# A change to a kernel

A Trainium2 kernel in raw Bass. Each change is traced through the code before it is run; then its result is given, and at the end why.

## The inputs

From the reference program:

~~~python
kernel_name = 'mk_seq_postln_d1_jaxref_r8_5db406'
~~~

The reference program's inputs, by name, type and shape:

~~~text
L0_attn_hidden_states: float32 [1, 2048, 128]
L0_attn_Wq: float32 [128, 256]
L0_attn_Wk: float32 [128, 256]
L0_attn_Wv: float32 [128, 1024]
L0_attn_Wo: float32 [1024, 128]
L0_ffn_P_w: float32 [64, 128]
L0_ffn_U1: float32 [12, 64]
L0_ffn_U2: float32 [12, 64]
L0_ffn_U3: float32 [12, 64]
L0_ffn_W1: float32 [12, 128, 128]
L0_ffn_W2: float32 [12, 128, 128]
L0_ffn_b2: float32 [12, 128]
~~~

## The kernel

This version passes the check below. Parts that the changes do not touch are left out, as marked.

~~~python
from contextlib import ExitStack
import numpy as np
import concourse.bass as bass
from concourse import mybir
F32 = mybir.dt.float32
BF16 = mybir.dt.bfloat16
F32R = mybir.dt.float32r
ALU = mybir.AluOpType
ACT = mybir.ActivationFunctionType
AX_X = mybir.AxisListType.X
T, D = 2048, 128
NH, DK, DV = 16, 16, 64
P = 128
NCH = T // P
BODY = 4
NIT = NCH // BODY
PAIR = 2 * P
GRP = 512
NA = DK + 1
NF = NA * (NA + 1) // 2
NX = NF - P
KFW = P + 32
DE = DV + 1
VW = DE + 1
HALVES = (slice(0, P // 2), slice(P // 2, P))
HPG = 4
NG = NH // HPG
HPB = 7
EPS_Z, EPS_LN = 1e-12, 1e-5
NPIECE = 6
Q_PARTS = (0, 1, 0, 2, 0, 1)
K_PARTS = (0, 0, 1, 0, 2, 1)
KS = NPIECE * DK
NE, NR, TOPK = 12, 3, 3
EU = 4
NU = NE // EU
ZW = NE + 5
SENT = 3.0e38
def shape_constants():
# ... lines 40 to 62 left out
    sentinels = np.tile(-SENT / 2.0 ** np.arange(5, dtype=np.float32), (P, NR, 1)).astype(np.float32)
    return c, sentinels
def count(it, k, per, extra):
    return it * (BODY * per) + (k * per + extra)
def row(tile, it, k):
    if isinstance(it, int):
        return tile[:, it * BODY + k]
    return tile[:, bass.ds(it * BODY + k, 1)].squeeze(1)
def columns(tile, it, k):
    if isinstance(it, int):
        return tile[:, (it * BODY + k) * P:(it * BODY + k + 1) * P]
    return tile[:, bass.ds(it * (BODY * P) + k * P, P)]
def block_kernel(nc, x, xT, wqk, wkv, wo, p_w, uT, w1T, w2T, b2, consts, sents, out):
    parts_dram = nc.dram_tensor("qk_parts", [3, 2, NH * DK, T], BF16, kind="Internal").ap()
    with ExitStack() as ctx:
        def sb(name, shape, dt=F32):
            return ctx.enter_context(nc.sbuf_tensor(name, shape, dt))
        def sem(name):
            return ctx.enter_context(nc.semaphore(name))
        bank = [ctx.enter_context(nc.psum_tensor(f"bank{b}", [P, 512], F32)) for b in range(8)]
        state_bank, prep_bank, out_bank = bank[0:3], bank[3:6], bank[6:8]
        x_all = sb("x_all", [P, NCH, D])
        xT_all = sb("xT_all", [D, T])
        wqk_sb = sb("wqk_sb", [D, 2 * NH * DK])
        wkv_sb = sb("wkv_sb", [D, NH * DV + NH * DK])
        wkv_hi, wkv_lo = (sb(f"wkv_{n}", [D, NH * DV + NH * DK], F32R) for n in ("hi", "lo"))
        wo_sb = sb("wo_sb", [P, NH * DV // P, D])
        cst = sb("cst", [P, 3 * P + 36])
# ... lines 91 to 95 left out
        uT_sb = sb("uT_sb", [64, NR * NE])
        route_w = sb("route_w", [D, P])
        b2_sb = sb("b2_sb", [P, D])
        w1_sb = sb("w1_sb", [D, NE * D])
        w2_sb = sb("w2_sb", [D, NE * D])
        sent_sb = sb("sent_sb", [P, NR, 5])
        x1_all = sb("x1_all", [P, NCH, D])
        x1T_all = sb("x1T_all", [D, T])
        z_all = sb("z_all", [P, NCH, NR, NE])
        zm_all = sb("zm_all", [P, NCH, NR, NE])
        zmax_all = sb("zmax_all", [P, NCH, NR])
# ... lines 107 to 134 left out
        x1T = sb("x1T", [D, P])
# ... lines 136 to 138 left out
        with ExitStack() as room:
            def part_tile(name, dt=BF16):
                return room.enter_context(nc.sbuf_tensor(name, [P, 4, GRP], dt))
            hi = [part_tile(f"hi{b}") for b in range(2)]
            mid = [part_tile(f"mid{b}") for b in range(2)]
            low = [part_tile(f"low{b}") for b in range(2)]
            rem = part_tile("rem", F32)
        w1_hi, w1_lo, w2_hi, w2_lo = (sb(n, [D, NE * D], F32R) for n in ("w1_hi", "w1_lo", "w2_hi", "w2_lo"))
        xb = [sb(f"xb{b}", [D, P]) for b in range(BODY)]
        acc1, acc2 = sb("acc1", [P, 2, D]), sb("acc2", [P, 2, D])
        ostats = sb("ostats", [P, 6])
        half1, half2 = sb("half1", [P, 2, D]), sb("half2", [P, 2, D])
        hsum = [sb(f"hsum{b}", [P, D]) for b in range(2)]
        pair1, pair2 = sb("pair1", [P, D]), sb("pair2", [P, D])
        with ExitStack() as room:
            q_st, k_st = ([room.enter_context(nc.sbuf_tensor(f"{n}_st{b}", [KS, NH, PAIR], BF16)) for b in range(2)]
                          for n in "qk")
        prod1, prod2 = sb("prod1", [P, EU, D]), sb("prod2", [P, EU + 1, D])
        rest1, rest2, rest3 = sb("rest1", [P, D]), sb("rest2", [P, D]), sb("rest3", [P, D])
        hh = [sb(f"hh{b}", [P, D]) for b in range(2)]
        hT = sb("hT", [P, P])
        cT = sb("cT", [P, P])
        omv_c = sb("omv_c", [P, 2])
        omv, osd, ors = sb("omv", [P, NCH, 2]), sb("osd", [P, NCH]), sb("ors", [P, NCH])
        in_qk, in_xT, in_kv, in_cst, in_routers, in_x, in_wo, in_ffn, in_b2 = (
            sem(f"loaded_{n}") for n in ("wqk_and_first_x", "xT", "wkv", "consts", "routers", "x", "wo", "experts", "b2"))
        proj_done, hi_ready, rem_ready = sem("proj_done"), sem("hi_ready"), sem("rem_ready")
        mid_ready, low_ready, low_ready_g = sem("mid_ready"), sem("low_ready"), sem("low_ready_gpsimd")
        stored = [[sem(f"parts_stored{b}_{n}") for n in "qk"] for b in range(2)]
# ... lines 168 to 179 left out
        passed, passed_g = sem("passed"), sem("passed_gpsimd")
        x1t_saved, wkv_ready = sem("x1t_saved"), sem("wkv_parts_ready")
        N_INIT_V, N_INIT_G = 4, 7
        SPLIT = (slice(0, NCH - BODY), slice(NCH - BODY, NCH))
        STORED = 3 * 16
        mix_step, sh_ready, ex_ready, mix_ready = (sem(n) for n in ("mix_step", "sh_ready", "ex_ready", "mix_ready"))
        xb_ready, l1_done, l2_done, turned, took = (sem(n) for n in ("xb_ready", "l1_done", "l2_done", "turned", "took"))
        b2_done, mixed1, mixed2, prod1_ready, prod2_ready = (sem(n) for n in ("b2_done", "mixed1", "mixed2", "prod1_ready", "prod2_ready"))
        hsum_ready, h_ready, half1_ready, half2_ready = (sem(n) for n in ("hsum_ready", "h_ready", "half1_ready", "half2_ready"))
        sum_step, rest3_ready, pair2_ready = (sem(n) for n in ("sum_step", "rest3_ready", "pair2_ready"))
        ysum_ready, ovar_ready, osd_ready, ors_ready, oc_ready, ostep = (sem(n) for n in ("ysum_ready", "ovar_ready", "osd_ready", "ors_ready", "oc_ready", "ostep"))
        out_saved = sem("out_saved")
        DVE_E = 2 * EU
        with nc.Block() as block:
            @block.sync
            def _(sp):
                sp.dma_start(wqk_sb[:], wqk).then_inc(in_qk, 16)
                sp.dma_start(xT_all[:, 0:GRP], xT[:, 0:GRP]).then_inc(in_qk, 16)
                sp.dma_start(xT_all[:, GRP:T], xT[:, GRP:T]).then_inc(in_xT, 16)
                sp.dma_start(cst[:], consts).then_inc(in_cst, 16)
                sp.dma_start(wkv_sb[:], wkv).then_inc(in_kv, 16)
                sp.dma_start(pw_sb[:], p_w).then_inc(in_routers, 16)
                sp.dma_start(uT_sb[:], uT).then_inc(in_routers, 16)
                sp.dma_start(sent_sb[:], sents).then_inc(in_routers, 16)
                def store_parts(g):
                    for which in range(2):
# ... lines 206 to 228 left out
                for b in range(2):
                    for which in range(2):
                        sp.wait_ge(stored[b][which], STORED * 3)
                sp.dma_start(w1_sb[:], w1T).then_inc(in_ffn, 16)
                sp.dma_start(w2_sb[:], w2T).then_inc(in_ffn, 16)
                with sp.Fori(0, NIT - 1) as it:
                    for b in range(2):
                        sp.wait_ge(s_done, count(it, 2 * b + 2, NG, 0))
                        load_pair(b, it * 2 + (2 + b))
                for g in range(NIT):
                    sp.wait_ge(oc_ready, BODY * (g + 1))
                    sp.dma_start(out[g * BODY * P:(g + 1) * BODY * P, :].rearrange("(c p) d -> p c d", p=P),
                                 x1_all[:, g * BODY:(g + 1) * BODY, :]).then_inc(out_saved, 16)
                sp.wait_ge(out_saved, 16 * NIT)
            @block.tensor
            def _(pe):
# ... lines 245 to 359 left out
                def turn_y(it, k, u):
                    ob = out_bank[(9 * k + 4 + u) % 2]
                    pe.wait_ge(yn_ready, count(it, k, NG, 4 if u else 3))
                    for j in range(4):
                        y2 = yn[:].rearrange("p h e -> p (h e)")
                        mm = nc.tensor.transpose(ob[:, j * P:(j + 1) * P], y2[:, (4 * u + j) * P:(4 * u + j + 1) * P], ident)
                    mm.then_inc(yt_done, 1)
# ... lines 367 to 374 left out
                def turn_x1(it, k):
                    ob = out_bank[(9 * k + 7) % 2]
                    pe.wait_ge(x1_ready, count(it, k, 1, 1))
                    nc.tensor.transpose(ob[:, 0:P], x1c[:], ident).then_inc(x1t_done, 1)
# ... lines 379 to 382 left out
                def chunk(it, k):
                    n = k + 1
                    for g in range(NG):
                        attend(it, k, g)
                        prep_group(it, n, g)
                    grow_state(it, k, 0)
                    prep_rest(it, n)
                    prep_scores(it, n, 0)
                    prep_scores(it, n, 1)
                    turn_y(it, k, 0)
                    turn_y(it, k, 1)
                    grow_state(it, k, 1)
                    grow_state(it, k, 2)
                    prep_scores(it, n, 2)
                    project_y(it, k)
                    prep_scores(it, n, 3)
                    grow_rest(it, k)
                    prep_kv(it, n, 0)
                    prep_kv(it, n, 1)
                    turn_x1(it, k)
                    prep_kv(it, n, 2)
                    route(it, k)
# ... lines 405 to 414 left out
                        chunk(it, k)
                for k in range(BODY - 1):
                    chunk(NIT - 1, k)
                def first(it, k, units):
                    pe.wait_ge(xb_ready, count(it, k, 2, 1))
                    for u in units:
                        if u == 2:
                            pe.wait_ge(prod1_ready, count(it, k, 1, 1))
                        else:
                            pe.wait_ge(mixed1, count(it, k, DVE_E, EU * (u + 1)))
                        nc.tensor.matmul(bank[u][:], xb[k % BODY][:], w1_sb[:, u * 512:(u + 1) * 512],
                                         start=True, stop=True).then_inc(l1_done, 1)
                def turn(it, k):
                    pe.wait_ge(took, count(it, k, 2, 2))
                    pe.wait_ge(h_ready, count(it, k, 1, 1))
                    pe.wait_ge(xb_ready, count(it, k, 2, 2))
                    nc.tensor.transpose(bank[6][:, 0:P], hh[k % 2][:], ident)
                    nc.tensor.transpose(bank[6][:, P:2 * P], cw[k % BODY][:], ident).then_inc(turned, 1)
                def second(it, k):
                    pe.wait_ge(took, count(it, k, 2, 4))
                    pe.wait_ge(prod2_ready, count(it, k, 1, 1))
                    nc.tensor.matmul(bank[7][:, 0:D], cT[:], b2_sb[:], start=True, stop=True)
                    for u in (2, 0, 1):
                        if u < 2:
                            pe.wait_ge(mixed2, count(it, k, DVE_E, EU * (u + 1)))
                        nc.tensor.matmul(bank[3 + u][:], hT[:], w2_sb[:, u * 512:(u + 1) * 512],
                                         start=True, stop=True).then_inc(l2_done, 1)
                def step_behind(it, k, left):
                    if left >= 2:
                        first(it, k + 2, (2, 0))
# ... lines 445 to 453 left out
                turn_y(*last, 0)
                turn_y(*last, 1)
                project_y(*last)
                pe.wait_ge(in_ffn, 32)
                first(0, 0, (2, 0, 1))
                turn_x1(*last)
                first(0, 1, (2, 0))
# ... lines 461 to 472 left out
            def _(act):
                def part(t, dst, src, ready):
                    nc.scalar.activation(dst[:, t, :], src, ACT.Copy).then_inc(ready, 1)
# ... lines 476 to 496 left out
                def load_table(function):
                    nc.scalar.activation(table_probe[:], one_col, function)
                def query_squares(it, k, g):
                    act.wait_ge(qf_done, count(it, k, NG, g + 1))
                    nc.scalar.activation(qf[:, HPG * g:HPG * g + HPG, :], prep_bank[g % 3][:].rearrange("p (h n) -> p h n", h=HPG),
                                         ACT.Square, bias=main_bias).then_inc(qf_ready, 1)
# ... lines 503 to 535 left out
                    nc.scalar.activation(sd[:], mv[:, 1:2], ACT.Sqrt, bias=eps_col).then_inc(sd_ready, 1)
                def take_turned_x1(it, k):
                    act.wait_ge(x1t_done, count(it, k, 1, 1))
                    act.wait_ge(x1t_saved, count(it, k, 1, 1))
                    nc.scalar.activation(x1T[:], out_bank[(9 * k + 7) % 2][:, 0:P], ACT.Copy).then_inc(x1t_ready, 1)
                def routing_exp(half):
                    act.wait_ge(sh_ready, half + 1)
                    e = ex[:, SPLIT[half]].rearrange("p c r e -> p (c r e)")
                    nc.scalar.activation(e, e, ACT.Exp).then_inc(ex_ready, 1)
                def chunk(it, k, routing=False):
                    n = k + 1
                    query_squares(it, n, 0)
                    if routing:
                        routing_exp(0)
                    for g in range(1, NG):
                        query_squares(it, n, g)
                    take_state(it, k, 0)
                    rest_squares(it, n)
                    score_squares(it, n, 0)
                    take_turned_y(it, k, 0)
                    take_turned_y(it, k, 1)
                    score_squares(it, n, 1)
                    take_state(it, k, 1)
                    score_squares(it, n, 2)
                    score_squares(it, n, 3)
                    deviation(it, k)
                    take_state(it, k, 2)
                    take_turned_x1(it, k)
                    take_values(it, n, 0)
                    take_values(it, n, 1)
# ... lines 566 to 575 left out
                        chunk(it, k)
                load_table(ACT.Sqrt)
                for k in range(BODY - 1):
                    chunk(NIT - 1, k, routing=(k == 2))
                act.sem_inc(took, 2)
                act.sem_inc(prod1_ready, 1)
                act.sem_inc(prod2_ready, 1)
                def weigh(it, k, r, b, dst):
                    for j in range(EU):
                        e = (r * NE) + 2 * EU + j
                        last = nc.scalar.activation(dst[:, j, :], bank[b][:, j * D:(j + 1) * D], ACT.Copy,
                                                    scale=cw[k % BODY][:, e:e + 1])
                    return last
                def hidden_products(it, k):
                    act.wait_ge(xb_ready, count(it, k, 2, 2))
                    act.wait_ge(l1_done, count(it, k, NU, 1))
                    act.wait_ge(half1_ready, count(it, k, 1, 1))
                    weigh(it, k, 0, 2, prod1).then_inc(prod1_ready, 1)
                def output_products(it, k):
                    act.wait_ge(l2_done, count(it, k, NU, 1))
                    act.wait_ge(rest3_ready, count(it, k, 1, 1))
                    nc.scalar.activation(prod2[:, EU, :], bank[7][:, 0:D], ACT.Copy)
                    weigh(it, k, 1, 5, prod2).then_inc(prod2_ready, 1)
                def gelu(it, k):
                    act.wait_ge(hsum_ready, count(it, k, 1, 1))
                    nc.scalar.activation(hh[k % 2][:], hsum[k % 2][:], ACT.Gelu).then_inc(h_ready, 1)
                def take(it, k):
                    act.wait_ge(turned, count(it, k, 1, 1))
                    nc.scalar.activation(hT[:], bank[6][:, 0:P], ACT.Copy).then_inc(took, 1)
                    nc.scalar.activation(cT[:], bank[6][:, P:2 * P], ACT.Copy).then_inc(took, 1)
                def deviations(half):
                    c = SPLIT[half]
                    act.wait_ge(ovar_ready, c.stop)
                    nc.scalar.activation(osd[:, c], omv[:, c, 1], ACT.Sqrt, bias=eps_col).then_inc(osd_ready, 1)
                def expert_chunk(it, k, left):
                    output_products(it, k)
                    if left >= 1:
                        gelu(it, k + 1)
                        take(it, k + 1)
                    if left >= 2:
                        hidden_products(it, k + 2)
                last = (NIT - 1, BODY - 1)
                take_turned_y(*last, 0)
                take_turned_y(*last, 1)
                deviation(*last)
                hidden_products(0, 0)
                take_turned_x1(*last)
                hidden_products(0, 1)
                gelu(0, 0)
                take(0, 0)
                routing_exp(1)
                with act.Fori(0, NIT - 1) as it:
# ... lines 628 to 636 left out
            def _(dve):
# ... lines 638 to 664 left out
                PER = 17
                at_chunk = [0, 0, 0]
                def step(ins):
                    it, k, done = at_chunk
                    ins.then_inc(dve_step, 1)
                    at_chunk[2] = done + 1
                    dve.wait_ge(dve_step, count(it, k, PER, done + 1))
                def normalize(it, k, g):
                    ob = out_bank[(9 * k + g) % 2][:, 0:HPG * DE].rearrange("p (h e) -> p h e", e=DE)
                    heads = slice(HPG * g, HPG * g + HPG)
                    dve.wait_ge(y_done, count(it, k, NG, g + 1))
                    step(nc.vector.tensor_scalar(den[:, heads], ob[:, :, DV], 2 * EPS_Z, None, ALU.add))
                    step(nc.vector.reciprocal(rden[:, heads], den[:, heads]))
                    nc.vector.tensor_tensor(yn[:, heads, :], ob[:, :, 0:DV],
                                            rden[:, heads].unsqueeze(2).broadcast_to([P, HPG, DV]),
                                            ALU.mult).then_inc(yn_ready, 1)
                def mask_scores(it, k, g):
                    heads = slice(HPG * g, HPG * g + HPG)
                    dve.wait_ge(sq_ready, count(it, k, NG, g + 1))
                    nc.vector.scalar_tensor_tensor(out=at[:, heads, :], in0=sq[:, heads, :], scalar=1.0,
                                                   in1=mask.unsqueeze(1).broadcast_to([P, HPG, P]),
                                                   op0=ALU.add, op1=ALU.mult).then_inc(at_ready, 1)
# ... lines 687 to 734 left out
                def link(ins):
                    done[0] += 1
                    ins.then_inc(mix_step, 1)
                    dve.wait_ge(mix_step, done[0])
# ... lines 739 to 745 left out
                def routing_weights(half):
# ... lines 747 to 750 left out
                    link(nc.vector.reduce_sum(total, mix, AX_X))
                    link(nc.vector.reciprocal(inverse, total))
                    nc.vector.tensor_tensor(mix, mix, inverse.unsqueeze(2).broadcast_to([P, mix.shape[1], NE]), ALU.mult).then_inc(mix_ready, 1)
                def chunk(it, k, between=None):
                    n = k + 1
                    at_chunk[:] = [it, k, 0]
                    normalize(it, k, 0)
                    normalize(it, k, 1)
                    key_diagonal(it, k)
                    normalize(it, k, 2)
                    normalize(it, k, 3)
                    if between:
                        between(0)
                    mask_scores(it, n, 0)
                    mask_scores(it, n, 1)
                    add_residual(it, k)
                    norm(it, k)
                    mask_scores(it, n, 2)
                    mask_scores(it, n, 3)
                    take_keys(it, n)
                    take_routes(it, k)
                    choose(it, k)
                    assert at_chunk[2] == PER
# ... lines 774 to 777 left out
                    for k in range(BODY):
                        chunk(it, k)
                for k in range(BODY - 1):
                    chunk(NIT - 1, k, between=(None, routing_shift, routing_weights)[k])
                dve.sem_inc(mixed1, DVE_E)
                dve.sem_inc(mixed2, DVE_E)
                dve.sem_inc(ysum_ready, 1)
                def mixture(it, k, r, banks, done_sem, acc, mixed, seed=None):
                    dve.wait_ge(xb_ready, count(it, k, 2, 2))
                    for e in range(DVE_E):
                        if e % EU == 0:
                            dve.wait_ge(done_sem, count(it, k, NU, e // EU + 2))
                        src = banks[e // EU][:, (e % EU) * D:(e % EU + 1) * D]
                        a, w = acc[:, e % 2, :], cw[k % BODY][:, r * NE + e:r * NE + e + 1]
                        if e >= 2:
                            dve.wait_ge(mixed, count(it, k, DVE_E, DVE_E + e - 1))
                            ins = nc.vector.scalar_tensor_tensor(out=a, in0=src, scalar=w, in1=a, op0=ALU.mult, op1=ALU.add)
                        elif e == 0 and seed is not None:
                            ins = nc.vector.scalar_tensor_tensor(out=a, in0=src, scalar=w, in1=seed, op0=ALU.mult, op1=ALU.add)
                        else:
                            ins = nc.vector.tensor_scalar(a, src, w, None, ALU.mult)
                        ins.then_inc(mixed, 1)
                def hidden(it, k, first=False):
                    if not first or k:
                        dve.wait_ge(hsum_ready, count(it, k, 1, 0))
                    mixture(it, k, 0, bank[0:2], l1_done, acc1, mixed1)
                def output_mixture(it, k):
                    mixture(it, k, 1, bank[3:5], l2_done, acc2, mixed2, seed=row(x1_all, it, k))
                    dve.wait_ge(mixed2, count(it, k, DVE_E, 2 * DVE_E))
                    nc.vector.tensor_tensor(pair2[:], acc2[:, 0, :], acc2[:, 1, :], ALU.add).then_inc(pair2_ready, 1)
                def output_sum(it, k):
                    dve.wait_ge(pair2_ready, count(it, k, 1, 1))
                    dve.wait_ge(rest3_ready, count(it, k, 1, 2))
                    dve.sem_inc(passed, 1)
                    nc.vector.tensor_tensor(row(x1_all, it, k), pair2[:], rest3[:], ALU.add).then_inc(ysum_ready, 1)
                    dve.wait_ge(ysum_ready, count(it, k, 1, 2))
                    dve.sem_inc(passed, 1)
                    nc.vector.bn_stats(ostats[:], row(x1_all, it, k)).then_inc(ostep, 1)
# ... lines 816 to 855 left out
            def _(pool):
# ... lines 857 to 865 left out
                nc.gpsimd.memset(v1[:, :, DV], 1.0).then_inc(init_g, 1)
                pool.sem_inc(kp_ready, 1)
                pool.sem_inc(x1_saved, 1)
                pool.sem_inc(x1t_saved, 1)
                pool.wait_ge(init_g, N_INIT_G)
                pool.dma_start(b2_sb[2 * NE:3 * NE, :], b2).then_inc(in_b2, 16)
                pool.sem_inc(low_ready_g, 2)
                with pool.Fori(0, T // GRP // 2) as gg:
# ... lines 874 to 892 left out
                def keep_x1(it, k):
                    pool.wait_ge(x1_ready, count(it, k, 1, 1))
                    nc.gpsimd.tensor_copy(row(x1_all, it, k), x1c[:]).then_inc(x1_saved, 1)
                    pool.wait_ge(x1t_ready, count(it, k, 1, 2))
                    nc.gpsimd.tensor_copy(columns(x1T_all, it, k), x1T[:]).then_inc(x1t_saved, 1)
                pool.wait_ge(in_kv, 16)
                nc.gpsimd.tensor_copy(wkv_hi[:], wkv_sb[:]).then_inc(wkv_ready, 1)
                pool.wait_ge(wkv_ready, 1)
                nc.gpsimd.tensor_tensor(wkv_lo[:], wkv_sb[:], wkv_hi[:], ALU.subtract).then_inc(wkv_ready, 1)
                pool.wait_ge(in_qk, 32)
                pool.wait_ge(in_xT, 16)
                take_x(0, 0, first=True)
                pool.wait_ge(init_v, 3)
# ... lines 906 to 913 left out
                    keep_x1(NIT - 1, k)
                    key_products(NIT - 1, k + 1)
                pool.sem_inc(half1_ready, 1)
                pool.sem_inc(rest3_ready, 1)
                at_chunk = [0, 0, 0]
                def step(ins):
                    it, k, n = at_chunk
                    ins.then_inc(sum_step, 1)
                    at_chunk[2] = n + 1
                    pool.wait_ge(sum_step, BEFORE + count(it, k, PER, n + 1) if it is not None else n + 1)
                PER, BEFORE = 4, 4
                def stage(it, k, first=False):
                    if first:
                        pool.wait_ge(x1t_saved, NCH)
                        pool.wait_ge(mix_ready, 1)
                    else:
                        pool.wait_ge(mixed2, count(it, k, DVE_E, -2 * DVE_E))
                        pool.wait_ge(prod2_ready, count(it, k, 1, -2))
                        pool.sem_inc(passed_g, 1)
                    nc.gpsimd.tensor_copy(xb[k % BODY][:], columns(x1T_all, it, k)).then_inc(xb_ready, 1)
                    nc.gpsimd.tensor_copy(cw[k % BODY][:, 0:NR * NE], row(mix_all, it, k).rearrange("p r e -> p (r e)"))\
                      .then_inc(xb_ready, 1)
                def hidden_sum(it, k, first=False):
                    pool.wait_ge(prod1_ready, count(it, k, 1, 2))
                    step(nc.gpsimd.tensor_tensor(half1[:], prod1[:, 0:2, :], prod1[:, 2:4, :], ALU.add))
                    nc.gpsimd.tensor_tensor(rest1[:], half1[:, 0, :], half1[:, 1, :], ALU.add).then_inc(half1_ready, 1)
                    pool.wait_ge(mixed1, count(it, k, DVE_E, 2 * DVE_E))
                    step(nc.gpsimd.tensor_tensor(pair1[:], acc1[:, 0, :], acc1[:, 1, :], ALU.add))
                    pool.wait_ge(half1_ready, count(it, k, 1, 2))
                    if not first:
                        pool.wait_ge(h_ready, count(it, k, 1, -1))
                    nc.gpsimd.tensor_tensor(hsum[k % 2][:], pair1[:], rest1[:], ALU.add).then_inc(hsum_ready, 1)
                def output_rest(it, k):
                    pool.wait_ge(prod2_ready, count(it, k, 1, 2))
                    step(nc.gpsimd.tensor_tensor(half2[:], prod2[:, 0:2, :], prod2[:, 2:4, :], ALU.add))
                    step(nc.gpsimd.tensor_tensor(rest2[:], half2[:, 0, :], half2[:, 1, :], ALU.add))
                    pool.wait_ge(ysum_ready, count(it, k, 1, 1))
                    nc.gpsimd.tensor_tensor(rest3[:], rest2[:], prod2[:, EU, :], ALU.add).then_inc(rest3_ready, 1)
                pool.wait_ge(in_ffn, 32)
                pool.wait_ge(s_done, NG * NCH)
                for k in range(2):
                    stage(0, k, first=True)
                at_chunk[:] = [None, 0, 0]
                hidden_sum(0, 0, first=True)
                keep_x1(NIT - 1, BODY - 1)
                stage(0, 2, first=True)
                hidden_sum(0, 1, first=True)
                stage(0, 3, first=True)
                pool.wait_ge(x1t_saved, NCH + 1)
                pool.wait_ge(mix_ready, 2)
                with pool.Fori(0, NIT - 1) as it:
                    for k in range(BODY):
                        at_chunk[:] = [it, k, 0]
                        output_rest(it, k)
                        hidden_sum(it, k + 2)
                        stage(it, k + BODY)
                        assert at_chunk[2] == PER
                for k in range(BODY):
                    at_chunk[:] = [NIT - 1, k, 0 if k < BODY - 1 else -2]
                    output_rest(NIT - 1, k)
                    if k + 2 < BODY:
                        hidden_sum(NIT - 1, k + 2)
def kernel(**inputs):
    import concourse.bacc as bacc
    from concourse.bass_utils import run_bass_kernel_spmd
    a = {n.removeprefix("L0_"): np.asarray(v) for n, v in inputs.items()}
    x = np.ascontiguousarray(a["attn_hidden_states"].reshape(T, D))
    consts, sents = shape_constants()
# ... lines 982 to 996 left out
    handles = [nc.dram_tensor(n, list(v.shape), F32, kind="ExternalInput").ap() for n, v in arrays.items()]
    out = nc.dram_tensor("out", [T, D], F32, kind="ExternalOutput").ap()
# ... lines 999 to 1002 left out
~~~

## The check

Each version is built for the chip and then run in the instruction-level simulator with its race detector on. The run must end, and the outputs must be finite and agree with the reference within bounds. A version can fail by a data race, a semaphore race, a deadlock, NaN or inf, wrong values, a read of memory that it has not written, or a refusal by the build. The simulator fills memory that was never written with NaN and refuses most reads of bytes that still belong to an earlier tile.

## Change 1, to the kernel above

~~~diff
--- before.py
+++ after.py
@@ -84,7 +84,8 @@
         x_all = sb("x_all", [P, NCH, D])
         xT_all = sb("xT_all", [D, T])
         wqk_sb = sb("wqk_sb", [D, 2 * NH * DK])
-        wkv_sb = sb("wkv_sb", [D, NH * DV + NH * DK])
+        w_raw = sb("w_raw", [D, NE * D])
+        wkv_sb = w_raw[:, 0:NH * DV + NH * DK]
         wkv_hi, wkv_lo = (sb(f"wkv_{n}", [D, NH * DV + NH * DK], F32R) for n in ("hi", "lo"))
         wo_sb = sb("wo_sb", [P, NH * DV // P, D])
         cst = sb("cst", [P, 3 * P + 36])
@@ -96,8 +97,6 @@
         uT_sb = sb("uT_sb", [64, NR * NE])
         route_w = sb("route_w", [D, P])
         b2_sb = sb("b2_sb", [P, D])
-        w1_sb = sb("w1_sb", [D, NE * D])
-        w2_sb = sb("w2_sb", [D, NE * D])
         sent_sb = sb("sent_sb", [P, NR, 5])
         x1_all = sb("x1_all", [P, NCH, D])
         x1T_all = sb("x1T_all", [D, T])
@@ -145,6 +144,7 @@
             rem = part_tile("rem", F32)
         w1_hi, w1_lo, w2_hi, w2_lo = (sb(n, [D, NE * D], F32R) for n in ("w1_hi", "w1_lo", "w2_hi", "w2_lo"))
         xb = [sb(f"xb{b}", [D, P]) for b in range(BODY)]
+        xb_hi, xb_lo = ([sb(f"xb_{n}{b}", [D, P], F32R) for b in range(2)] for n in ("hi", "lo"))
         acc1, acc2 = sb("acc1", [P, 2, D]), sb("acc2", [P, 2, D])
         ostats = sb("ostats", [P, 6])
         half1, half2 = sb("half1", [P, 2, D]), sb("half2", [P, 2, D])
@@ -153,15 +153,17 @@
         with ExitStack() as room:
             q_st, k_st = ([room.enter_context(nc.sbuf_tensor(f"{n}_st{b}", [KS, NH, PAIR], BF16)) for b in range(2)]
                           for n in "qk")
-        prod1, prod2 = sb("prod1", [P, EU, D]), sb("prod2", [P, EU + 1, D])
-        rest1, rest2, rest3 = sb("rest1", [P, D]), sb("rest2", [P, D]), sb("rest3", [P, D])
+        prod1, prod2 = sb("prod1", [P, EU, D]), sb("prod2", [P, EU, D])
+        rest1, rest2 = sb("rest1", [P, D]), sb("rest2", [P, D])
         hh = [sb(f"hh{b}", [P, D]) for b in range(2)]
+        c3b2 = sb("c3b2", [P, D])
         hT = sb("hT", [P, P])
+        hT_hi, hT_lo = sb("hT_hi", [P, P], F32R), sb("hT_lo", [P, P], F32R)
         cT = sb("cT", [P, P])
         omv_c = sb("omv_c", [P, 2])
         omv, osd, ors = sb("omv", [P, NCH, 2]), sb("osd", [P, NCH]), sb("ors", [P, NCH])
-        in_qk, in_xT, in_kv, in_cst, in_routers, in_x, in_wo, in_ffn, in_b2 = (
-            sem(f"loaded_{n}") for n in ("wqk_and_first_x", "xT", "wkv", "consts", "routers", "x", "wo", "experts", "b2"))
+        in_qk, in_xT, in_kv, in_cst, in_routers, in_x, in_wo, in_w1, in_w2, in_b2 = (
+            sem(f"loaded_{n}") for n in ("wqk_and_first_x", "xT", "wkv", "consts", "routers", "x", "wo", "w1", "w2", "b2"))
         proj_done, hi_ready, rem_ready = sem("proj_done"), sem("hi_ready"), sem("rem_ready")
         mid_ready, low_ready, low_ready_g = sem("mid_ready"), sem("low_ready"), sem("low_ready_gpsimd")
         stored = [[sem(f"parts_stored{b}_{n}") for n in "qk"] for b in range(2)]
@@ -183,10 +185,14 @@
         SPLIT = (slice(0, NCH - BODY), slice(NCH - BODY, NCH))
         STORED = 3 * 16
         mix_step, sh_ready, ex_ready, mix_ready = (sem(n) for n in ("mix_step", "sh_ready", "ex_ready", "mix_ready"))
-        xb_ready, l1_done, l2_done, turned, took = (sem(n) for n in ("xb_ready", "l1_done", "l2_done", "turned", "took"))
+        cw_ready, l1_done, l2_done, turned, took = (sem(n) for n in ("cw_ready", "l1_done", "l2_done", "turned", "took"))
+        xb_loaded = [sem(f"xb_loaded{b}") for b in range(BODY)]
+        b2_ready = sem("b2_ready")
+        xhi_ready, xlo_ready = sem("x1T_hi_ready"), sem("x1T_lo_ready")
+        w_hi_ready, w_lo_ready, hlo_ready = sem("w_hi_ready"), sem("w_lo_ready"), sem("hidden_lo_ready")
         b2_done, mixed1, mixed2, prod1_ready, prod2_ready = (sem(n) for n in ("b2_done", "mixed1", "mixed2", "prod1_ready", "prod2_ready"))
         hsum_ready, h_ready, half1_ready, half2_ready = (sem(n) for n in ("hsum_ready", "h_ready", "half1_ready", "half2_ready"))
-        sum_step, rest3_ready, pair2_ready = (sem(n) for n in ("sum_step", "rest3_ready", "pair2_ready"))
+        sum_step, rest2_ready, pair2_ready = (sem(n) for n in ("sum_step", "rest2_ready", "pair2_ready"))
         ysum_ready, ovar_ready, osd_ready, ors_ready, oc_ready, ostep = (sem(n) for n in ("ysum_ready", "ovar_ready", "osd_ready", "ors_ready", "oc_ready", "ostep"))
         out_saved = sem("out_saved")
         DVE_E = 2 * EU
@@ -197,7 +203,7 @@
                 sp.dma_start(xT_all[:, 0:GRP], xT[:, 0:GRP]).then_inc(in_qk, 16)
                 sp.dma_start(xT_all[:, GRP:T], xT[:, GRP:T]).then_inc(in_xT, 16)
                 sp.dma_start(cst[:], consts).then_inc(in_cst, 16)
-                sp.dma_start(wkv_sb[:], wkv).then_inc(in_kv, 16)
+                sp.dma_start(wkv_sb, wkv).then_inc(in_kv, 16)
                 sp.dma_start(pw_sb[:], p_w).then_inc(in_routers, 16)
                 sp.dma_start(uT_sb[:], uT).then_inc(in_routers, 16)
                 sp.dma_start(sent_sb[:], sents).then_inc(in_routers, 16)
@@ -229,12 +235,24 @@
                 for b in range(2):
                     for which in range(2):
                         sp.wait_ge(stored[b][which], STORED * 3)
-                sp.dma_start(w1_sb[:], w1T).then_inc(in_ffn, 16)
-                sp.dma_start(w2_sb[:], w2T).then_inc(in_ffn, 16)
+                sp.wait_ge(wkv_ready, 2)
+                sp.dma_start(w_raw[:], w1T).then_inc(in_w1, 16)
                 with sp.Fori(0, NIT - 1) as it:
                     for b in range(2):
                         sp.wait_ge(s_done, count(it, 2 * b + 2, NG, 0))
                         load_pair(b, it * 2 + (2 + b))
+                def stage(it, k):
+                    sp.dma_start(xb[k % BODY][:], columns(x1T_all, it, k)).then_inc(xb_loaded[k % BODY], 16)
+                sp.wait_ge(w_lo_ready, 1)
+                sp.dma_start(w_raw[:], w2T).then_inc(in_w2, 16)
+                sp.wait_ge(x1t_saved, BODY + 1)
+                for k in range(BODY):
+                    stage(0, k)
+                sp.wait_ge(x1t_saved, NCH + 1)
+                with sp.Fori(0, NIT - 1) as it:
+                    for k in range(BODY):
+                        sp.wait_ge(xlo_ready, count(it, k, 1, 1))
+                        stage(it, k + BODY)
                 for g in range(NIT):
                     sp.wait_ge(oc_ready, BODY * (g + 1))
                     sp.dma_start(out[g * BODY * P:(g + 1) * BODY * P, :].rearrange("(c p) d -> p c d", p=P),
@@ -415,30 +433,36 @@
                         chunk(it, k)
                 for k in range(BODY - 1):
                     chunk(NIT - 1, k)
+                def in_parts(dst, hi, lo, w_hi, w_lo, u):
+                    cols = slice(u * EU * D, (u + 1) * EU * D)
+                    nc.tensor.matmul(dst[:], hi[:], w_hi[:, cols], start=True, stop=False)
+                    nc.tensor.matmul(dst[:], hi[:], w_lo[:, cols], start=False, stop=False)
+                    return nc.tensor.matmul(dst[:], lo[:], w_hi[:, cols], start=False, stop=True)
                 def first(it, k, units):
-                    pe.wait_ge(xb_ready, count(it, k, 2, 1))
+                    pe.wait_ge(xhi_ready, count(it, k, 1, 1))
+                    pe.wait_ge(xlo_ready, count(it, k, 1, 1))
                     for u in units:
                         if u == 2:
                             pe.wait_ge(prod1_ready, count(it, k, 1, 1))
                         else:
                             pe.wait_ge(mixed1, count(it, k, DVE_E, EU * (u + 1)))
-                        nc.tensor.matmul(bank[u][:], xb[k % BODY][:], w1_sb[:, u * 512:(u + 1) * 512],
-                                         start=True, stop=True).then_inc(l1_done, 1)
+                        in_parts(bank[u], xb_hi[k % 2], xb_lo[k % 2], w1_hi, w1_lo, u).then_inc(l1_done, 1)
                 def turn(it, k):
-                    pe.wait_ge(took, count(it, k, 2, 2))
+                    pe.wait_ge(took, count(it, k, 3, 3))
                     pe.wait_ge(h_ready, count(it, k, 1, 1))
-                    pe.wait_ge(xb_ready, count(it, k, 2, 2))
+                    pe.wait_ge(cw_ready, count(it, k, 1, 1))
                     nc.tensor.transpose(bank[6][:, 0:P], hh[k % 2][:], ident)
                     nc.tensor.transpose(bank[6][:, P:2 * P], cw[k % BODY][:], ident).then_inc(turned, 1)
                 def second(it, k):
-                    pe.wait_ge(took, count(it, k, 2, 4))
+                    pe.wait_ge(took, count(it, k, 3, 6))
                     pe.wait_ge(prod2_ready, count(it, k, 1, 1))
-                    nc.tensor.matmul(bank[7][:, 0:D], cT[:], b2_sb[:], start=True, stop=True)
+                    pe.wait_ge(mixed2, count(it, k, DVE_E, 2))
+                    pe.wait_ge(hlo_ready, count(it, k, 1, 1))
+                    nc.tensor.matmul(bank[7][:, 0:D], cT[:], b2_sb[:], start=True, stop=True).then_inc(b2_done, 1)
                     for u in (2, 0, 1):
                         if u < 2:
                             pe.wait_ge(mixed2, count(it, k, DVE_E, EU * (u + 1)))
-                        nc.tensor.matmul(bank[3 + u][:], hT[:], w2_sb[:, u * 512:(u + 1) * 512],
-                                         start=True, stop=True).then_inc(l2_done, 1)
+                        in_parts(bank[3 + u], hT_hi, hT_lo, w2_hi, w2_lo, u).then_inc(l2_done, 1)
                 def step_behind(it, k, left):
                     if left >= 2:
                         first(it, k + 2, (2, 0))
@@ -454,7 +478,8 @@
                 turn_y(*last, 0)
                 turn_y(*last, 1)
                 project_y(*last)
-                pe.wait_ge(in_ffn, 32)
+                pe.wait_ge(w_hi_ready, 2)
+                pe.wait_ge(w_lo_ready, 2)
                 first(0, 0, (2, 0, 1))
                 turn_x1(*last)
                 first(0, 1, (2, 0))
@@ -542,12 +567,21 @@
                     act.wait_ge(sh_ready, half + 1)
                     e = ex[:, SPLIT[half]].rearrange("p c r e -> p (c r e)")
                     nc.scalar.activation(e, e, ACT.Exp).then_inc(ex_ready, 1)
-                def chunk(it, k, routing=False):
+                def expert_weights_high(dst, loaded, piece):
+                    if piece == 0:
+                        act.wait_ge(loaded, 16)
+                    cols = slice(piece * EU * D, (piece + 1) * EU * D)
+                    cast = nc.scalar.activation(dst[:, cols], w_raw[:, cols], ACT.Copy)
+                    if piece == NU - 1:
+                        cast.then_inc(w_hi_ready, 1)
+                def chunk(it, k, routing=False, weights=None):
                     n = k + 1
                     query_squares(it, n, 0)
                     if routing:
                         routing_exp(0)
                     for g in range(1, NG):
+                        if weights:
+                            expert_weights_high(*weights, g - 1)
                         query_squares(it, n, g)
                     take_state(it, k, 0)
                     rest_squares(it, n)
@@ -576,8 +610,8 @@
                         chunk(it, k)
                 load_table(ACT.Sqrt)
                 for k in range(BODY - 1):
-                    chunk(NIT - 1, k, routing=(k == 2))
-                act.sem_inc(took, 2)
+                    chunk(NIT - 1, k, routing=(k == 1), weights=((w1_hi, in_w1), None, (w2_hi, in_w2))[k])
+                act.sem_inc(took, 3)
                 act.sem_inc(prod1_ready, 1)
                 act.sem_inc(prod2_ready, 1)
                 def weigh(it, k, r, b, dst):
@@ -587,26 +621,33 @@
                                                     scale=cw[k % BODY][:, e:e + 1])
                     return last
                 def hidden_products(it, k):
-                    act.wait_ge(xb_ready, count(it, k, 2, 2))
+                    act.wait_ge(cw_ready, count(it, k, 1, 1))
                     act.wait_ge(l1_done, count(it, k, NU, 1))
                     act.wait_ge(half1_ready, count(it, k, 1, 1))
                     weigh(it, k, 0, 2, prod1).then_inc(prod1_ready, 1)
                 def output_products(it, k):
+                    act.wait_ge(b2_done, count(it, k, 1, 1))
+                    nc.scalar.activation(c3b2[:], bank[7][:, 0:D], ACT.Copy).then_inc(b2_ready, 1)
                     act.wait_ge(l2_done, count(it, k, NU, 1))
-                    act.wait_ge(rest3_ready, count(it, k, 1, 1))
-                    nc.scalar.activation(prod2[:, EU, :], bank[7][:, 0:D], ACT.Copy)
+                    act.wait_ge(rest2_ready, count(it, k, 1, 1))
                     weigh(it, k, 1, 5, prod2).then_inc(prod2_ready, 1)
                 def gelu(it, k):
                     act.wait_ge(hsum_ready, count(it, k, 1, 1))
                     nc.scalar.activation(hh[k % 2][:], hsum[k % 2][:], ACT.Gelu).then_inc(h_ready, 1)
                 def take(it, k):
                     act.wait_ge(turned, count(it, k, 1, 1))
+                    nc.scalar.activation(hT_hi[:], bank[6][:, 0:P], ACT.Copy).then_inc(took, 1)
                     nc.scalar.activation(hT[:], bank[6][:, 0:P], ACT.Copy).then_inc(took, 1)
                     nc.scalar.activation(cT[:], bank[6][:, P:2 * P], ACT.Copy).then_inc(took, 1)
                 def deviations(half):
                     c = SPLIT[half]
                     act.wait_ge(ovar_ready, c.stop)
                     nc.scalar.activation(osd[:, c], omv[:, c, 1], ACT.Sqrt, bias=eps_col).then_inc(osd_ready, 1)
+                def x1_high(it, k, earlier=True):
+                    act.wait_ge(xb_loaded[k % BODY], (it + (k // BODY + 1)) * 16)
+                    if earlier:
+                        act.wait_ge(l1_done, count(it, k, NU, -NU))
+                    nc.scalar.activation(xb_hi[k % 2][:], xb[k % BODY][:], ACT.Copy).then_inc(xhi_ready, 1)
                 def expert_chunk(it, k, left):
                     output_products(it, k)
                     if left >= 1:
@@ -614,6 +655,10 @@
                         take(it, k + 1)
                     if left >= 2:
                         hidden_products(it, k + 2)
+                    if left >= 3:
+                        x1_high(it, k + 3)
+                x1_high(0, 0, earlier=False)
+                x1_high(0, 1, earlier=False)
                 last = (NIT - 1, BODY - 1)
                 take_turned_y(*last, 0)
                 take_turned_y(*last, 1)
@@ -621,6 +666,7 @@
                 hidden_products(0, 0)
                 take_turned_x1(*last)
                 hidden_products(0, 1)
+                x1_high(0, 2)
                 gelu(0, 0)
                 take(0, 0)
                 routing_exp(1)
@@ -751,6 +797,9 @@
                     link(nc.vector.reduce_sum(total, mix, AX_X))
                     link(nc.vector.reciprocal(inverse, total))
                     nc.vector.tensor_tensor(mix, mix, inverse.unsqueeze(2).broadcast_to([P, mix.shape[1], NE]), ALU.mult).then_inc(mix_ready, 1)
+                def expert_weights_low(hi, lo, n):
+                    dve.wait_ge(w_hi_ready, n)
+                    nc.vector.tensor_tensor(lo[:], w_raw[:], hi[:], ALU.subtract).then_inc(w_lo_ready, 1)
                 def chunk(it, k, between=None):
                     n = k + 1
                     at_chunk[:] = [it, k, 0]
@@ -760,7 +809,7 @@
                     normalize(it, k, 2)
                     normalize(it, k, 3)
                     if between:
-                        between(0)
+                        between()
                     mask_scores(it, n, 0)
                     mask_scores(it, n, 1)
                     add_residual(it, k)
@@ -778,12 +827,14 @@
                     for k in range(BODY):
                         chunk(it, k)
                 for k in range(BODY - 1):
-                    chunk(NIT - 1, k, between=(None, routing_shift, routing_weights)[k])
+                    chunk(NIT - 1, k, between=(lambda: (routing_shift(0), expert_weights_low(w1_hi, w1_lo, 1)),
+                                               lambda: routing_weights(0),
+                                               lambda: expert_weights_low(w2_hi, w2_lo, 2))[k])
                 dve.sem_inc(mixed1, DVE_E)
                 dve.sem_inc(mixed2, DVE_E)
                 dve.sem_inc(ysum_ready, 1)
-                def mixture(it, k, r, banks, done_sem, acc, mixed, seed=None):
-                    dve.wait_ge(xb_ready, count(it, k, 2, 2))
+                def mixture(it, k, r, banks, done_sem, acc, mixed, seeds=(None, None)):
+                    dve.wait_ge(cw_ready, count(it, k, 1, 1))
                     for e in range(DVE_E):
                         if e % EU == 0:
                             dve.wait_ge(done_sem, count(it, k, NU, e // EU + 2))
@@ -792,8 +843,8 @@
                         if e >= 2:
                             dve.wait_ge(mixed, count(it, k, DVE_E, DVE_E + e - 1))
                             ins = nc.vector.scalar_tensor_tensor(out=a, in0=src, scalar=w, in1=a, op0=ALU.mult, op1=ALU.add)
-                        elif e == 0 and seed is not None:
-                            ins = nc.vector.scalar_tensor_tensor(out=a, in0=src, scalar=w, in1=seed, op0=ALU.mult, op1=ALU.add)
+                        elif seeds[e] is not None:
+                            ins = nc.vector.scalar_tensor_tensor(out=a, in0=src, scalar=w, in1=seeds[e], op0=ALU.mult, op1=ALU.add)
                         else:
                             ins = nc.vector.tensor_scalar(a, src, w, None, ALU.mult)
                         ins.then_inc(mixed, 1)
@@ -802,14 +853,15 @@
                         dve.wait_ge(hsum_ready, count(it, k, 1, 0))
                     mixture(it, k, 0, bank[0:2], l1_done, acc1, mixed1)
                 def output_mixture(it, k):
-                    mixture(it, k, 1, bank[3:5], l2_done, acc2, mixed2, seed=row(x1_all, it, k))
+                    dve.wait_ge(b2_ready, count(it, k, 1, 1))
+                    mixture(it, k, 1, bank[3:5], l2_done, acc2, mixed2, seeds=(row(x1_all, it, k), c3b2[:]))
                     dve.wait_ge(mixed2, count(it, k, DVE_E, 2 * DVE_E))
                     nc.vector.tensor_tensor(pair2[:], acc2[:, 0, :], acc2[:, 1, :], ALU.add).then_inc(pair2_ready, 1)
                 def output_sum(it, k):
                     dve.wait_ge(pair2_ready, count(it, k, 1, 1))
-                    dve.wait_ge(rest3_ready, count(it, k, 1, 2))
+                    dve.wait_ge(rest2_ready, count(it, k, 1, 2))
                     dve.sem_inc(passed, 1)
-                    nc.vector.tensor_tensor(row(x1_all, it, k), pair2[:], rest3[:], ALU.add).then_inc(ysum_ready, 1)
+                    nc.vector.tensor_tensor(row(x1_all, it, k), pair2[:], rest2[:], ALU.add).then_inc(ysum_ready, 1)
                     dve.wait_ge(ysum_ready, count(it, k, 1, 2))
                     dve.sem_inc(passed, 1)
                     nc.vector.bn_stats(ostats[:], row(x1_all, it, k)).then_inc(ostep, 1)
@@ -896,9 +948,9 @@
                     pool.wait_ge(x1t_ready, count(it, k, 1, 2))
                     nc.gpsimd.tensor_copy(columns(x1T_all, it, k), x1T[:]).then_inc(x1t_saved, 1)
                 pool.wait_ge(in_kv, 16)
-                nc.gpsimd.tensor_copy(wkv_hi[:], wkv_sb[:]).then_inc(wkv_ready, 1)
+                nc.gpsimd.tensor_copy(wkv_hi[:], wkv_sb).then_inc(wkv_ready, 1)
                 pool.wait_ge(wkv_ready, 1)
-                nc.gpsimd.tensor_tensor(wkv_lo[:], wkv_sb[:], wkv_hi[:], ALU.subtract).then_inc(wkv_ready, 1)
+                nc.gpsimd.tensor_tensor(wkv_lo[:], wkv_sb, wkv_hi[:], ALU.subtract).then_inc(wkv_ready, 1)
                 pool.wait_ge(in_qk, 32)
                 pool.wait_ge(in_xT, 16)
                 take_x(0, 0, first=True)
@@ -914,25 +966,29 @@
                     keep_x1(NIT - 1, k)
                     key_products(NIT - 1, k + 1)
                 pool.sem_inc(half1_ready, 1)
-                pool.sem_inc(rest3_ready, 1)
+                pool.sem_inc(rest2_ready, 1)
                 at_chunk = [0, 0, 0]
                 def step(ins):
                     it, k, n = at_chunk
                     ins.then_inc(sum_step, 1)
                     at_chunk[2] = n + 1
                     pool.wait_ge(sum_step, BEFORE + count(it, k, PER, n + 1) if it is not None else n + 1)
-                PER, BEFORE = 4, 4
+                PER, BEFORE = 3, 4
+                def hidden_low(it, k):
+                    pool.wait_ge(took, count(it, k, 3, 5))
+                    pool.wait_ge(l2_done, count(it, k, NU, 0))
+                    nc.gpsimd.tensor_tensor(hT_lo[:], hT[:], hT_hi[:], ALU.subtract).then_inc(hlo_ready, 1)
+                def x1_low(it, k):
+                    pool.wait_ge(xhi_ready, count(it, k, 1, 1))
+                    nc.gpsimd.tensor_tensor(xb_lo[k % 2][:], xb[k % BODY][:], xb_hi[k % 2][:], ALU.subtract).then_inc(xlo_ready, 1)
                 def stage(it, k, first=False):
                     if first:
-                        pool.wait_ge(x1t_saved, NCH)
                         pool.wait_ge(mix_ready, 1)
                     else:
                         pool.wait_ge(mixed2, count(it, k, DVE_E, -2 * DVE_E))
                         pool.wait_ge(prod2_ready, count(it, k, 1, -2))
-                        pool.sem_inc(passed_g, 1)
-                    nc.gpsimd.tensor_copy(xb[k % BODY][:], columns(x1T_all, it, k)).then_inc(xb_ready, 1)
                     nc.gpsimd.tensor_copy(cw[k % BODY][:, 0:NR * NE], row(mix_all, it, k).rearrange("p r e -> p (r e)"))\
-                      .then_inc(xb_ready, 1)
+                      .then_inc(cw_ready, 1)
                 def hidden_sum(it, k, first=False):
                     pool.wait_ge(prod1_ready, count(it, k, 1, 2))
                     step(nc.gpsimd.tensor_tensor(half1[:], prod1[:, 0:2, :], prod1[:, 2:4, :], ALU.add))
@@ -946,33 +1002,39 @@
                 def output_rest(it, k):
                     pool.wait_ge(prod2_ready, count(it, k, 1, 2))
                     step(nc.gpsimd.tensor_tensor(half2[:], prod2[:, 0:2, :], prod2[:, 2:4, :], ALU.add))
-                    step(nc.gpsimd.tensor_tensor(rest2[:], half2[:, 0, :], half2[:, 1, :], ALU.add))
                     pool.wait_ge(ysum_ready, count(it, k, 1, 1))
-                    nc.gpsimd.tensor_tensor(rest3[:], rest2[:], prod2[:, EU, :], ALU.add).then_inc(rest3_ready, 1)
-                pool.wait_ge(in_ffn, 32)
+                    nc.gpsimd.tensor_tensor(rest2[:], half2[:, 0, :], half2[:, 1, :], ALU.add).then_inc(rest2_ready, 1)
+                pool.wait_ge(in_w1, 16)
                 pool.wait_ge(s_done, NG * NCH)
-                for k in range(2):
+                for k in range(BODY):
                     stage(0, k, first=True)
+                x1_low(0, 0)
+                x1_low(0, 1)
                 at_chunk[:] = [None, 0, 0]
                 hidden_sum(0, 0, first=True)
                 keep_x1(NIT - 1, BODY - 1)
-                stage(0, 2, first=True)
+                x1_low(0, 2)
+                hidden_low(0, 0)
                 hidden_sum(0, 1, first=True)
-                stage(0, 3, first=True)
-                pool.wait_ge(x1t_saved, NCH + 1)
                 pool.wait_ge(mix_ready, 2)
                 with pool.Fori(0, NIT - 1) as it:
                     for k in range(BODY):
                         at_chunk[:] = [it, k, 0]
                         output_rest(it, k)
+                        hidden_low(it, k + 1)
                         hidden_sum(it, k + 2)
+                        x1_low(it, k + 3)
                         stage(it, k + BODY)
                         assert at_chunk[2] == PER
                 for k in range(BODY):
                     at_chunk[:] = [NIT - 1, k, 0 if k < BODY - 1 else -2]
                     output_rest(NIT - 1, k)
+                    if k + 1 < BODY:
+                        hidden_low(NIT - 1, k + 1)
                     if k + 2 < BODY:
                         hidden_sum(NIT - 1, k + 2)
+                    if k + 3 < BODY:
+                        x1_low(NIT - 1, k + 3)
 def kernel(**inputs):
     import concourse.bacc as bacc
     from concourse.bass_utils import run_bass_kernel_spmd
~~~

### Trace

1. Hunks in order.
 - SBUF: `w_raw` [128,1536] replaces `wkv_sb`, `w1_sb` and `w2_sb`. New: `xb_hi`/`xb_lo` (2 slots each), `c3b2`, `hT_hi`, `hT_lo`. `rest3` and the fifth slice of `prod2` go.
 - Semaphores: `in_w1`, `in_w2`, `cw_ready`, `xb_loaded[4]`, `b2_ready`, `xhi_ready`, `xlo_ready`, `w_hi_ready`, `w_lo_ready`, `hlo_ready`, `rest2_ready`.
 - SP: loads w1 and w2 in turn into `w_raw`, and stages `xb` by DMA.
 - PE: three F32R matmuls per unit; `b2_done` added; `took` becomes three per chunk.
 - ACT: weight casts, `hT_hi`, `x1_high`, `c3b2`; routing exp one chunk earlier.
 - DVE: low weight parts, two seeds.
 - Pool: `hidden_low`, `x1_low`, shorter `output_rest` and `stage`, PER 3.

2. `w_raw` lifetimes. Does w1 land on wkv data still being read? wkv takes 1024+256=1280 of 1536 columns. Pool's hi copy and subtraction each add one to `wkv_ready`; SP waits for 2. w2 is issued after `w_lo_ready` 1, which DVE raises after `w_hi_ready` 1. That increment sits on ACT's third cast; the Trainium skill (PSUM page) calls ScalarE's queue strict FIFO, and pieces 0 and 1 run ahead of piece 2. All w1 readers are therefore finished.

3. Weight-phase deadlock? ACT chunk (3,0) casts before query groups 1..3, waiting on `in_w1` only. SP's pair loop last waits for `s_done` (8+4)*4=48, reached after chunk 11. DVE chunk (3,0) runs all four `normalize` calls before waiting for `w_hi_ready` 1, so the output banks are freed for `attend`. ACT chunk (3,2) needs w2, SP needs DVE's chunk (3,0), and DVE's chunk (3,2) needs ACT's cast. The chain only runs forward.

4. Routing moved earlier. `routing_shift(0)` at k=0 covers chunks 0..11, whose `choose` precedes it in DVE order. ACT's exp at k=1 needs `sh_ready` 1 from k=0; `routing_weights(0)` at DVE k=1 follows that exp, itself behind only query group 0. The bodies of shift and choose are partly left out. The call order, and so the `mix_step` order, is unchanged.

5. Aliasing through the closed `room` blocks. Part tiles take 6*4096+8192=32768 bytes. The four weight parts take the first 24576, then `xb` 2048, `xb_hi/lo` 2048, then acc and half tiles. Are the old tiles finished? SP waits for every `stored` count before w1. `w1_hi` follows `in_w1`, `xb` follows in SP order, `xb_hi` follows `xb_loaded`, Pool waits for `in_w1`, and DVE's acc writes follow `cw_ready`. Over `q_st`, the tiles `prod1`, `hh`, `hT*`, `c3b2`, `cT` are written only after `l1_done`, `turned` or `b2_done`, which PE raises behind its score matmuls. SBUF use shrinks overall.

6. `xb` by DMA. SP waits for `x1t_saved` 5: one initial increment plus chunks 0..3. Before the loop it waits for 17, all 16 chunks. Stage(it,k+4) waits for `xlo_ready` 4it+k+1, and that subtraction follows `x1_high` on the same slot. For it=1,k=1, chunk 8's `x1_high(it,4)` waits for (1+2)*16=48: the third load of slot 0. The last, chunk 15, waits for (3+1)*16=64: the fourth load of slot 3. Only one load per `xb_loaded` semaphore is in flight, so partial counts cannot mix. The largest source column is 2*512+7*128+128=2048, in bounds.

7. `xb_hi`/`xb_lo` slot reuse. `x1_high` for chunk 2 waits for `l1_done` 3, chunk 0 complete; chunk 3 waits for 6; chunk 15 for 45. Three increments come per chunk, one after each three-matmul group. `x1_low` waits for `xhi_ready`, so it inherits this ordering. Both slots are free in time.

8. `hT` split. `took` starts at 3; hi, full and cT raise it to 4, 5, 6. `hidden_low(0,0)` waits for 5, `second(0)` for 6, `turn(1)` for 6. Could `take(k+1)` overwrite `hT` during Pool's subtraction? `second(k)` waits for `hlo_ready` k+1. Whether `turn(k+1)` follows `second(k)` is in omitted lines of `step_behind`; the original single `hT`, read by `second(k)`, relied on exactly that order and no printed line alters it. `hT_lo` is rewritten for k+1 after `l2_done` 3(k+1).

9. `c3b2` and bank 7. `second(k)` waits for `mixed2` 8k+2, which is element 1 of chunk k-1, the reader of `c3b2`. DVE reached it after `b2_ready` k, so ACT's bank-7 read had ended too. ACT reads after `b2_done`, and DVE waits for `b2_ready` k+1 before the seed. `seeds[e]` is indexed only for e=0,1. The value once added from `prod2[:,EU,:]` now enters once as a seed.

10. Pool sums. Startup has 2+2 steps, matching BEFORE=4. In the loop 1+2=3. In the tail, after k=2 the count is 4+42+1=47; k=3 starts at -2 and waits for 4+45-1=48, the next value. `rest2` overwrites only after `ysum_ready` k+1. ACT rewrites `prod2` after `rest2_ready` k+1, so `half2` and its reads have finished.

11. `cw` and x1 rows. Stage k+4 waits for `mixed2` 8k+16 and `prod2_ready` k+2, chunk k's last readers. `mix_ready` 2 precedes every row above 11. The removed `x1t_saved` wait guarded `x1T_all`, which Pool no longer reads there. DVE's x1 seed rows were copied earlier on Pool. The Trainium skill (GPSIMD page) warns that consecutive Pool instructions do not join the cores. Completion of the `cw` copy needs all eight cores, and each has already passed its share of the x1 copy. For row 15, keep_x1 lies ahead of the loop's stages.

12. Steady cycle? Pool k: rest(k), low(k+1), sum(k+2), `x1_low(k+3)`. ACT k: outputs(k), gelu and take(k+1), products(k+2), `x1_high(k+3)`. PE's first(k+2) needs `xlo_ready` k+3, from Pool's previous trip. Low(k+1) needs turn(k+1), which needs gelu(k+1), whose sum came a trip earlier. No cycle closes. The `left` value ACT's loop passes is left out; the printed code does not settle it, and a value below 3 would starve `xhi_ready`.

13. Operands. F32R outputs from ACT, DVE and Pool feed F32R matmuls, 512 columns in one bank, with start on the first of three only. Pool's operands are all in SBUF. The removed `passed_g` increment leaves a wait directly before a copy with a register offset; `keep_x1` already has that shape. Hidden uses of renamed semaphores cannot be checked.

14. Weighing: no printed line gives a fault. The riskiest new access is Pool reading `hT`/`hT_hi` before ACT's next take, closed by `pe.wait_ge(hlo_ready, count(it, k, 1, 1))` given the PE order in step 8. The remaining doubt is the unseen `left` argument and unseen names. The forecast is a pass.

Verdict before the run: it passes the check (chance of passing: 77 in 100).

### Result

The version passed the check.

## Why change 1 passed

A near version was refused by the build:

~~~text
ValueError: only gpsimd can initiate dmas that cast (dtypes that differ, or float32r to float32r), but attempted to cast in_=AP(tensor=SBTensorHandle(name='x1T_hi', shape=VecI64([128, 2048]), dtype=dt.float32r, base_partition=0, manual_sbuf_range=None, manual_base_name=None, donated_from=None), offset=0, ap=[[2048, 128], [1, 128]], const_val=None, runtime_checks=(), dep_tracking_offset=None) to out=AP(tensor=SBTensorHandle(name='xb_hi0', shape=VecI64([128, 128]), dtype=dt.float32r, base_partition=0, manual_sbuf_range=None, manual_base_name=None, donated_from=None), offset=0, ap=[[128, 128], [1, 128]], const_val=None, runtime_checks=(), dep_tracking_offset=None)
[cut]
~~~

From that version to this one (the hunks that bear on the fault; 12 others are left out):

~~~diff
--- before.py
+++ after.py
@@ -100,5 +100,5 @@
         sent_sb = sb("sent_sb", [P, NR, 5])
         x1_all = sb("x1_all", [P, NCH, D])
-        x1T_hi, x1T_lo = sb("x1T_hi", [D, T], F32R), sb("x1T_lo", [D, T], F32R)
+        x1T_all = sb("x1T_all", [D, T])
         z_all = sb("z_all", [P, NCH, NR, NE])
         zm_all = sb("zm_all", [P, NCH, NR, NE])
@@ -144,5 +144,6 @@
             rem = part_tile("rem", F32)
         w1_hi, w1_lo, w2_hi, w2_lo = (sb(n, [D, NE * D], F32R) for n in ("w1_hi", "w1_lo", "w2_hi", "w2_lo"))
-        xb_hi, xb_lo = ([sb(f"xb_{n}{b}", [D, P], F32R) for b in range(BODY)] for n in ("hi", "lo"))
+        xb = [sb(f"xb{b}", [D, P]) for b in range(BODY)]
+        xb_hi, xb_lo = ([sb(f"xb_{n}{b}", [D, P], F32R) for b in range(2)] for n in ("hi", "lo"))
         acc1, acc2 = sb("acc1", [P, 2, D]), sb("acc2", [P, 2, D])
         ostats = sb("ostats", [P, 6])
@@ -239,15 +243,14 @@
                         load_pair(b, it * 2 + (2 + b))
                 def stage(it, k):
-                    for dst, src in ((xb_hi, x1T_hi), (xb_lo, x1T_lo)):
-                        sp.dma_start(dst[k % BODY][:], columns(src, it, k)).then_inc(xb_loaded[k % BODY], 16)
+                    sp.dma_start(xb[k % BODY][:], columns(x1T_all, it, k)).then_inc(xb_loaded[k % BODY], 16)
                 sp.wait_ge(w_lo_ready, 1)
                 sp.dma_start(w_raw[:], w2T).then_inc(in_w2, 16)
-                sp.wait_ge(x1t_saved, 2 * (BODY + 1))
+                sp.wait_ge(x1t_saved, BODY + 1)
                 for k in range(BODY):
                     stage(0, k)
-                sp.wait_ge(x1t_saved, 2 * (NCH + 1))
+                sp.wait_ge(x1t_saved, NCH + 1)
                 with sp.Fori(0, NIT - 1) as it:
                     for k in range(BODY):
-                        sp.wait_ge(l1_done, count(it, k, NU, NU))
+                        sp.wait_ge(xlo_ready, count(it, k, 1, 1))
                         stage(it, k + BODY)
                 for g in range(NIT):
@@ -437,5 +440,6 @@
                     return nc.tensor.matmul(dst[:], lo[:], w_hi[:, cols], start=False, stop=True)
                 def first(it, k, units):
-                    pe.wait_ge(xb_loaded[k % BODY], (it + (k // BODY + 1)) * (2 * 16))
+                    pe.wait_ge(xhi_ready, count(it, k, 1, 1))
+                    pe.wait_ge(xlo_ready, count(it, k, 1, 1))
                     for u in units:
                         if u == 2:
@@ -443,5 +447,5 @@
                         else:
                             pe.wait_ge(mixed1, count(it, k, DVE_E, EU * (u + 1)))
-                        in_parts(bank[u], xb_hi[k % BODY], xb_lo[k % BODY], w1_hi, w1_lo, u).then_inc(l1_done, 1)
+                        in_parts(bank[u], xb_hi[k % 2], xb_lo[k % 2], w1_hi, w1_lo, u).then_inc(l1_done, 1)
                 def turn(it, k):
                     pe.wait_ge(took, count(it, k, 3, 3))
@@ -638,4 +644,9 @@
                     act.wait_ge(ovar_ready, c.stop)
                     nc.scalar.activation(osd[:, c], omv[:, c, 1], ACT.Sqrt, bias=eps_col).then_inc(osd_ready, 1)
+                def x1_high(it, k, earlier=True):
+                    act.wait_ge(xb_loaded[k % BODY], (it + (k // BODY + 1)) * 16)
+                    if earlier:
+                        act.wait_ge(l1_done, count(it, k, NU, -NU))
+                    nc.scalar.activation(xb_hi[k % 2][:], xb[k % BODY][:], ACT.Copy).then_inc(xhi_ready, 1)
                 def expert_chunk(it, k, left):
                     output_products(it, k)
@@ -930,8 +947,5 @@
                     nc.gpsimd.tensor_copy(row(x1_all, it, k), x1c[:]).then_inc(x1_saved, 1)
                     pool.wait_ge(x1t_ready, count(it, k, 1, 2))
-                    nc.gpsimd.tensor_copy(columns(x1T_hi, it, k), x1T[:]).then_inc(x1t_saved, 1)
-                    pool.wait_ge(x1t_saved, count(it, k, 2, 3))
-                    pool.sem_inc(passed_g, 1)
-                    nc.gpsimd.tensor_tensor(columns(x1T_lo, it, k), x1T[:], columns(x1T_hi, it, k), ALU.subtract).then_inc(x1t_saved, 1)
+                    nc.gpsimd.tensor_copy(columns(x1T_all, it, k), x1T[:]).then_inc(x1t_saved, 1)
                 pool.wait_ge(in_kv, 16)
                 nc.gpsimd.tensor_copy(wkv_hi[:], wkv_sb).then_inc(wkv_ready, 1)
@@ -965,4 +979,7 @@
                     pool.wait_ge(l2_done, count(it, k, NU, 0))
                     nc.gpsimd.tensor_tensor(hT_lo[:], hT[:], hT_hi[:], ALU.subtract).then_inc(hlo_ready, 1)
+                def x1_low(it, k):
+                    pool.wait_ge(xhi_ready, count(it, k, 1, 1))
+                    nc.gpsimd.tensor_tensor(xb_lo[k % 2][:], xb[k % BODY][:], xb_hi[k % 2][:], ALU.subtract).then_inc(xlo_ready, 1)
                 def stage(it, k, first=False):
                     if first:
~~~

The place where it could most easily have broken is the staging of x1 for F32R matmuls. The refused version had SP run `sp.dma_start(dst[k % BODY][:], columns(src, it, k))` from `x1T_hi` to `xb_hi0`, both float32r. The message says "only gpsimd can initiate dmas that cast (dtypes that differ, or float32r to float32r)". The deciding rule is therefore the builder's, printed in the message. The Trainium skill's DMA page agrees: a float32r source is read as float32, a float32r destination always casts, and casting needs GpSimd.

Here `x1T_all` and `xb` use `sb`'s default F32. The line `sp.dma_start(xb[k % BODY][:], columns(x1T_all, it, k))` therefore moves equal types. The split into parts, which Pool made before the staging DMA in the refused version, now comes after it: ACT writes `xb_hi`, and Pool subtracts to make `xb_lo`.

The extra hop is ordered. ACT waits on `xb_loaded`, Pool on `xhi_ready`, PE on `xhi_ready` and `xlo_ready`. SP reloads a slot only after `sp.wait_ge(xlo_ready, count(it, k, 1, 1))`. The two-slot parts are protected by `act.wait_ge(l1_done, count(it, k, NU, -NU))`: chunk 2 waits for 3, and chunk 15 for 36+9-3=42, which means chunks 0 to 13 are complete.

The trace in hindsight. The forecast was right. Steps 6 and 7 carried it on ordering, but no step tested the SP DMA's dtypes. Step 13 checked float32r only for compute outputs and matmuls, so the rule behind the near version's refusal was missed.

Step 7 is false in one number: "chunk 15 for 45". The value is 42, and 42 suffices, because chunk 13 last used that slot.

Steps 3, 5, 8 and 12 rested partly on left-out lines: where `s_done` rises, the score matmuls, the order in `step_behind`, and the `left` argument. The simulator pass settles these for the checked run, as well as hidden uses of renamed semaphores. It settles nothing about the chip.

To carry over. When a change splits matmul operands into float32r parts and stages them by DMA, check both dtypes against the issuing engine: from SP, move float32 and make the float32r parts on a compute engine. Then recount the waits that protect the smaller set of slots.
